# A change to a kernel

A Trainium2 kernel in raw Bass. Each change is traced through the code before it is run; then its result is given, and at the end why.

## The inputs

From the reference program:

~~~python
kernel_name = 'mk_conv_seq_d2_conv_nchw512_6e242d'
~~~

The reference program's inputs, by name, type and shape:

~~~text
x: float32 [2, 512, 48, 48]
L0_conv_gn_w: float32 [512]
L0_conv_gn_b: float32 [512]
L0_conv_qkv_w: float32 [1536, 512]
L0_conv_qkv_b: float32 [1536]
L0_conv_proj_w: float32 [512, 512]
L0_conv_proj_b: float32 [512]
L1_conv_Wq: float32 [576, 512]
L1_conv_Wk: float32 [576, 512]
L1_conv_Wv: float32 [512, 512]
L1_conv_Wout: float32 [512, 512]
L1_conv_bout: float32 [512]
~~~

## The kernel

This version passes the check below. Parts that the changes do not touch are left out, as marked.

~~~python
from contextlib import ExitStack
import concourse.bass as bass
from concourse import mybir
F32 = mybir.dt.float32
ALU = mybir.AluOpType
ACT = mybir.ActivationFunctionType
AX = mybir.AxisListType
P = 128
SIDE = 48
B, C, HW = 2, 512, SIDE * SIDE
T = B * HW
CT = C // P
D = 64
PAIRS = C // (2 * D)
GROUP = C // 32
CH = 384
NCH = T // CH
TT = CH // P
KT = HW // P
JB = HW // CH
KC = KT // 3
NB = B * PAIRS * JB
SCALE = float(D) ** -0.5
GN_EPS = 1e-5
NORM_STEPS = 10
SHIFT_DVE = 208
SHIFT_LAG, EXP_LAG, PAIR_LAG, PV_LAG = 8, 9, 11, 11
TURN_AT, BROADCAST_AT = 0, 1
PV_COPY_AT, DEN_TURN_AT, DEN_SPREAD_AT, STORE_AT = 4, 3, 4, 4
def is_block(t, *numbers):
    return isinstance(t, int) and t in numbers
def sb_(ctx, nc, name, shape, dt=F32):
    return ctx.enter_context(nc.sbuf_tensor(name, shape, dt))
def norm_buffers(ctx, nc, psum, x_sb, par, gmat):
    N = B * CT
    gn = {"x": x_sb, "par": par, "gmat": gmat, "mean": psum[:, 6, 0:N], "pvar": psum[:, 7, 0:N],
          "stats": sb_(ctx, nc, "gn_stats", [P, N, JB, 6]), "mv": sb_(ctx, nc, "gn_mv", [P, N, 2])}
    for name in ("dif", "var", "sd", "rstd", "tmp", "scale", "shift"):
        gn[name] = sb_(ctx, nc, f"gn_{name}", [P, N])
    for name in ("parts_done", "tiles_done", "mean_mm", "dev_done", "var_mm", "var_done", "root_done", "step"):
        gn[name + "_sem"] = ctx.enter_context(nc.semaphore(name))
    gn["x_in"] = [ctx.enter_context(nc.semaphore(f"x_in{n}")) for n in range(N)]
    return gn
def norm_part(nc, dve, gn, n, j):
    b, c = divmod(n, CT)
    if j == 0:
        dve.wait_ge(gn["x_in"][n], 16)
    nc.vector.bn_stats(gn["stats"][:, n, j, :], gn["x"][:, c, b * HW + j * CH:b * HW + (j + 1) * CH])\
        .then_inc(gn["parts_done_sem"], 1)
def norm_tiles(nc, dve, gn, b):
    dve.wait_ge(gn["parts_done_sem"], CT * JB * (b + 1))
    for n in range(b * CT, (b + 1) * CT):
        nc.vector.bn_aggr(gn["mv"][:, n, :], gn["stats"][:, n, :, :]).then_inc(gn["tiles_done_sem"], 1)
def norm_mean(nc, pe, gn, b):
    s = slice(b * CT, (b + 1) * CT)
    pe.wait_ge(gn["tiles_done_sem"], CT * (b + 1))
    nc.tensor.matmul(gn["mean"][:, s], gn["gmat"], gn["mv"][:, s, 0], start=True, stop=True)\
        .then_inc(gn["mean_mm_sem"], 1)
def norm_variance(nc, pe, gn, b):
    s = slice(b * CT, (b + 1) * CT)
    pe.wait_ge(gn["dev_done_sem"], b + 1)
    nc.tensor.matmul(gn["pvar"][:, s], gn["gmat"], gn["var"][:, s], start=True, stop=True)\
        .then_inc(gn["var_mm_sem"], 1)
def norm_root(nc, act, gn, b):
    s = slice(b * CT, (b + 1) * CT)
    act.wait_ge(gn["var_done_sem"], b + 1)
    nc.scalar.activation(gn["sd"][:, s], gn["var"][:, s], ACT.Sqrt).then_inc(gn["root_done_sem"], 1)
# ... lines 68 to 73 left out
    def in_turn(ins):
        done[0] += 1
        ins.then_inc(step, 1)
        dve.wait_ge(step, done[0])
# ... lines 78 to 91 left out
    in_turn(nc.vector.tensor_tensor(scale, rs, gn["par"]["gn_w"], ALU.mult))
    in_turn(nc.vector.tensor_tensor(tmp, scale, mean, ALU.mult))
    in_turn(nc.vector.tensor_tensor(shift, gn["par"]["gn_b"], tmp, ALU.subtract))
    assert done[0] == (b + 1) * NORM_STEPS
def first_norm_stage(nc, gn, x_d, small, weights, w_in):
    with ExitStack() as ctx:
        small_in = ctx.enter_context(nc.semaphore("small_in"))
        block = ctx.enter_context(nc.Block())
        @block.sync
        def _(sp):
            def load_x(n):
                b, c = divmod(n, CT)
                sp.dma_start(gn["x"][:, c, b * HW:(b + 1) * HW],
                             x_d[c * P:(c + 1) * P, b * HW:(b + 1) * HW]).then_inc(gn["x_in"][n], 16)
            for n in range(CT):
                load_x(n)
                if n == 0:
                    for dst, src in small:
                        sp.dma_start(dst, src).then_inc(small_in, 16)
            for n, (dst, src) in enumerate(weights):
                sp.dma_start(dst, src).then_inc(w_in[n], 16)
            for n in range(CT, B * CT):
                load_x(n)
        @block.tensor
        def _(pe):
            pe.wait_ge(small_in, 16 * len(small))
            norm_mean(nc, pe, gn, 0)
            norm_variance(nc, pe, gn, 0)
        @block.scalar
        def _(act):
            norm_root(nc, act, gn, 0)
        @block.vector
        def _(dve):
            for n in range(CT):
                for j in range(JB):
                    norm_part(nc, dve, gn, n, j)
            norm_tiles(nc, dve, gn, 0)
            norm_scale(nc, dve, gn, 0)
def out_projection(nc, bank, w, att):
    for c in range(CT):
        mm = nc.tensor.matmul(bank, w[c], att[:, c, :], start=(c == 0), stop=(c == CT - 1))
    return mm
def qkv_stage(nc, name, psum, bufs, weights, w_in, qkv, norm=None, out_proj=None):
    with ExitStack() as ctx:
        def sem(n):
            return ctx.enter_context(nc.semaphore(f"{name}_{n}"))
# ... lines 138 to 154 left out
        MT = 2 * CT
        def qk_bank(m):
            return psum[:, m % 4, 0:CH]
        def v_bank(p, tt):
            return psum[:, 4 + (TT * p + tt) % 2, 0:C]
        def out_bank(m):
            return psum[:, 6 + m % 2, 0:CH]
        def tokens(i):
            return bass.ds(i * CH, CH)
        def pairs_of_chunks(engine, pair):
            pair(0, False)
            with engine.Fori(1, NCH // 2 - 1) as it:
                pair(it, False)
            pair(NCH // 2 - 1, True)
        def add_embedding(engine, m):
            rows = bufs["emb_parts"][:, m, 0:SIDE].unsqueeze(2).broadcast_to([P, SIDE, SIDE])
            cols = bufs["emb_parts"][:, m, SIDE:2 * SIDE].unsqueeze(1).broadcast_to([P, SIDE, SIDE])
            return engine.tensor_tensor(bufs["emb_table"][:, m, :].rearrange("p (h w) -> p h w", h=SIDE),
                                        rows, cols, ALU.add)
        @block.sync
        def _(sp):
            def load_att(i, p):
                sp.dma_start(att[p][:, :, :], out_proj["att"].rearrange("(c p) t -> p c t", p=P)[:, :, tokens(i)])\
                    .then_inc(att_in[p], 16)
            def load_res(i, p):
                sp.dma_start(res[p][:, :, :], out_proj["res"].rearrange("(c p) t -> p c t", p=P)[:, :, tokens(i)])\
                    .then_inc(res_in[p], 16)
            for dst, src, signal in weights:
                sp.dma_start(dst, src).then_inc(signal, 16)
            if out_proj:
                load_att(1, 1)
                load_res(1, 1)
            def pair(it, last):
                for p in range(2):
                    i = 2 * it + p
                    if out_proj:
                        if not last:
                            sp.wait_ge(out_mm, CT * (i + 1))
                            load_att(i + 2, p)
                        sp.wait_ge(xc_ready, CT * (i + 1))
                        if not last:
                            load_res(i + 2, p)
                        sp.dma_start(out_proj["dst"].rearrange("(c p) t -> p c t", p=P)[:, :, tokens(i)],
                                     xc[p][:, :, :]).then_inc(x_stored[p], 16)
                    for half, stored in ((0, q_stored), (1, k_stored)):
                        sp.wait_ge(qk_out, MT * i + CT * (half + 1))
                        sp.dma_start(qkv["qk"].rearrange("m p t -> p m t")[:, half * CT:(half + 1) * CT, tokens(i)],
                                     qk[half][:, :, :]).then_inc(stored, 16)
                    sp.wait_ge(v_done, TT * (i + 1))
                    sp.dma_start(qkv["v"][tokens(i), :].rearrange("(a p) d -> p a d", p=P),
                                 vo[p][:, :, :]).then_inc(v_stored[p], 16)
            pairs_of_chunks(sp, pair)
            for p in range(2):
                if out_proj:
                    sp.wait_ge(x_stored[p], 16 * (NCH // 2))
                sp.wait_ge(v_stored[p], 16 * (NCH // 2))
            sp.wait_ge(q_stored, 16 * NCH)
            sp.wait_ge(k_stored, 16 * NCH)
        @block.tensor
        def _(pe):
            def out_tiles(i, p):
                pe.wait_ge(att_in[p], 16 * (i // 2 + 1))
                for m in range(CT):
                    if m >= 2:
                        pe.wait_ge(xc_ready, CT * i + m - 1)
                    elif m == 0 and not is_block(i, 0):
                        pe.wait_ge(xc_ready, CT * i)
                    w = [out_proj["w"][:, c, m * P:(m + 1) * P] for c in range(CT)]
                    out_projection(nc, out_bank(m), w, att[p]).then_inc(out_mm, 1)
            if emb:
                pe.wait_ge(w_in[emb["w_at"]], 16)
                pe.wait_ge(w_in[emb["x_at"]], 16)
                for m in range(MT):
                    mm = nc.tensor.matmul(psum[:, 4 + m // 4, (m % 4) * P:(m % 4) * P + 2 * SIDE],
                                          emb["w"][:, m * P:(m + 1) * P], emb["x"][:, :], start=True, stop=True)
                mm.then_inc(emb_mm, 1)
            if out_proj:
                pe.wait_ge(w_in[out_proj["w_at"]], 16)
                out_tiles(0, 0)
            pe.wait_ge(w_in[qkv["w_at"]], 16)
            def pair(it, last):
                for p in range(2):
                    i = 2 * it + p
                    pe.wait_ge(xc_ready, CT * (i + 1))
                    for m in range(MT):
                        if m >= 4:
                            pe.wait_ge(qk_out, MT * i + m - 3)
                        elif m == 0 and not is_block(i, 0):
                            pe.wait_ge(qk_out, MT * i)
                        for c in range(CT):
                            mm = nc.tensor.matmul(qk_bank(m), qkv["w"][:, c, m * P:(m + 1) * P], xc[p][:, c, :],
                                                  start=(c == 0), stop=(c == CT - 1))
                        mm.then_inc(qk_mm, 1)
                    if norm and is_block(i, 1):
                        norm_mean(nc, pe, norm, 1)
                    if out_proj and not (last and p == 1):
                        out_tiles(i + 1, 1 - p)
                    if is_block(i, 0):
                        pe.wait_ge(w_in[qkv["wv_at"]], 16)
                        if emb:
                            pe.wait_ge(emb_copied, 1)
                    for tt in range(TT):
                        if tt >= 2:
                            pe.wait_ge(v_done, TT * i + tt - 1)
                        elif tt == 0 and not is_block(i, 0):
                            pe.wait_ge(v_done, TT * i)
                        for c in range(CT):
                            mm = nc.tensor.matmul(v_bank(p, tt), xc[p][:, c, tt * P:(tt + 1) * P], qkv["wv"][:, c, :],
                                                  start=(c == 0), stop=(c == CT - 1))
                        mm.then_inc(v_mm, 1)
                        if norm and is_block(i, 1) and tt == 0:
                            norm_variance(nc, pe, norm, 1)
            pairs_of_chunks(pe, pair)
        @block.scalar
        def _(act):
            if emb:
                act.wait_ge(emb_mm, 1)
                nc.scalar.activation(bufs["emb_parts"][:, :, :].rearrange("p (a m) t -> p a m t", a=2),
                                     psum[:, 4:6, :].rearrange("p a (m t) -> p a m t", m=4)[:, :, :, 0:2 * SIDE],
                                     ACT.Copy).then_inc(emb_copied, 1)
            def pair(it, last):
                for p in range(2):
                    i = 2 * it + p
                    for m in range(MT):
                        half, mt = divmod(m, CT)
                        if mt == 0 and not is_block(i, 0):
                            act.wait_ge((q_stored, k_stored)[half], 16 * i)
                        act.wait_ge(qk_mm, MT * i + m + 1)
                        nc.scalar.activation(qk[half][:, mt, :], qk_bank(m), ACT.Identity, bias=bias[:, m:m + 1])\
                            .then_inc(qk_out, 1)
                    if norm and is_block(i, 1):
                        norm_root(nc, act, norm, 1)
            if not emb:
                pairs_of_chunks(act, pair)
        @block.gpsimd
        def _(pool):
            if emb:
                pool.wait_ge(emb_copied, 1)
                for m in range(1, MT, 2):
                    add_embedding(nc.gpsimd, m).then_inc(emb_pool, 1)
# ... lines 295 to 334 left out
                                .then_inc(qk_out, 1)
                        if norm and is_block(i, 1):
                            for k in range(m * CT * JB // MT, (m + 1) * CT * JB // MT):
                                norm_part(nc, dve, norm, CT + k // JB, k % JB)
                    if norm and is_block(i, 1):
                        norm_tiles(nc, dve, norm, 1)
                    if not (last and p == 1):
                        input_chunk(i + 1, 1 - p)
                    if norm and is_block(i, 1):
                        norm_scale(nc, dve, norm, 1)
                    for tt in range(TT):
                        if tt == 0 and not is_block(i, 0, 1):
                            dve.wait_ge(v_stored[p], 16 * it)
                        dve.wait_ge(v_mm, TT * i + tt + 1)
                        if bv is not None and is_block(i, 0):
                            dve.wait_ge(w_in[qkv["bv_at"]], 16)
                        if bv is not None:
                            d = nc.vector.tensor_tensor(vo[p][:, tt, :], v_bank(p, tt), bv[:, :], ALU.add)
                        else:
                            d = nc.vector.tensor_copy(vo[p][:, tt, :], v_bank(p, tt))
                        d.then_inc(v_done, 1)
            def emb_of(i, m):
                return bufs["emb_table"][:, m, bass.ds(i % JB * CH, CH)]
            pairs_of_chunks(dve, pair)
def output_stage(nc, name, psum, bufs, early, bias, att_d, res_d, out_d):
    with ExitStack() as ctx:
        def sem(n):
            return ctx.enter_context(nc.semaphore(f"{name}_{n}"))
        xc, att, res = bufs["xc"], bufs["att"], bufs["res"]
        w, w_in = early["w"], early["w_in"]
        att_in = [early["att_in"], sem("att_in1")]
        res_in = [early["res_in"], sem("res_in1")]
        out_mm, summed = sem("out_mm"), sem("summed")
        stored = [sem(f"stored{p}") for p in range(2)]
        block = ctx.enter_context(nc.Block())
        def rows(d, i):
            return d.rearrange("(c p) t -> p c t", p=P)[:, :, bass.ds(i * CH, CH)]
        def bank(p, m):
            return psum[:, CT * p + m, 0:CH]
        @block.sync
        def _(sp):
            sp.dma_start(att[1][:, :, :], rows(att_d, 1)).then_inc(att_in[1], 16)
            sp.dma_start(res[1][:, :, :], rows(res_d, 1)).then_inc(res_in[1], 16)
            with sp.Fori(0, NCH // 2 - 1) as it:
                for p in range(2):
                    i = 2 * it + p
                    sp.wait_ge(out_mm, CT * (i + 1))
                    sp.dma_start(att[p][:, :, :], rows(att_d, i + 2)).then_inc(att_in[p], 16)
                    sp.wait_ge(summed, CT * (i + 1))
                    sp.dma_start(res[p][:, :, :], rows(res_d, i + 2)).then_inc(res_in[p], 16)
        @block.scalar
        def _(act):
            with act.Fori(0, NCH // 2) as it:
                for p in range(2):
                    act.wait_ge(summed, CT * (2 * it + p + 1))
                    act.dma_start(rows(out_d, 2 * it + p), xc[p][:, :, :]).then_inc(stored[p], 16)
            for p in range(2):
                act.wait_ge(stored[p], 16 * (NCH // 2))
        @block.tensor
        def _(pe):
            pe.wait_ge(w_in, 16)
            def pair(it):
                for p in range(2):
                    i = 2 * it + p
                    pe.wait_ge(att_in[p], 16 * (it + 1))
                    if not is_block(i, 0, 1):
                        pe.wait_ge(summed, CT * (i - 1))
                    for m in range(CT):
                        out_projection(nc, bank(p, m), [w[:, c, m * P:(m + 1) * P] for c in range(CT)], att[p])\
                            .then_inc(out_mm, 1)
            pair(0)
            with pe.Fori(1, NCH // 2) as it:
                pair(it)
        @block.vector
        def _(dve):
            def pair(it):
                for p in range(2):
                    i = 2 * it + p
                    dve.wait_ge(res_in[p], 16 * (it + 1))
                    if not is_block(i, 0, 1):
                        dve.wait_ge(stored[p], 16 * it)
                    for m in range(CT):
                        dve.wait_ge(out_mm, CT * i + m + 1)
                        nc.vector.scalar_tensor_tensor(out=xc[p][:, m, :], in0=bank(p, m), scalar=bias[:, m:m + 1],
                                                       in1=res[p][:, m, :], op0=ALU.add, op1=ALU.add)\
                            .then_inc(summed, 1)
            pair(0)
            with dve.Fori(1, NCH // 2) as it:
                pair(it)
def attention_stage(nc, name, psum, bufs, qk_d, v_d, att_d, next_loads):
    with ExitStack() as ctx:
        def sem(n):
            return ctx.enter_context(nc.semaphore(f"{name}_{n}"))
        kst, qst, vst, prob = bufs["kst"], bufs["qst"], bufs["vst"], bufs["prob"]
        run, fold, mx, mcol = bufs["run"], bufs["fold"], bufs["mx"], bufs["mcol"]
        den, dsum, dcol, dwide = bufs["den"], bufs["dsum"], bufs["dcol"], bufs["dwide"]
        pvr, ob, two_tiles = bufs["pvr"], bufs["ob"], bufs["two_tiles"]
        ones, ident = bufs["ones"], bufs["ident"]
        q_in = [sem(f"q_in{p}") for p in range(2)]
        k_in = [sem(f"k_in{c}") for c in range(KC)]
        v_in = [sem(f"v_in{c}") for c in range(KC)]
        scored = sem("scored")
        copied = sem("copied")
        maxed = sem("maxed")
        folded = sem("folded")
        turned = sem("turned")
        reduced = sem("reduced")
        broadcast = sem("broadcast")
        mx_ready = sem("mx_ready")
        dve_shifted, pool_shifted = sem("dve_shifted"), sem("pool_shifted")
        exp_done = sem("exp_done")
        paired = sem("paired")
        weighed, pv_done = sem("weighed"), sem("pv_done")
        den_copied, pv_copied = sem("den_copied"), sem("pv_copied")
        den_turned, den_summed, inverted = sem("den_turned"), sem("den_summed"), sem("inverted")
        widened, spread = sem("widened"), sem("spread")
        normed = sem("normed")
        stored = [sem(f"stored{p}") for p in range(2)]
        block = ctx.enter_context(nc.Block())
        def slot(t, s):
            return KT * t + s + 1
        def scored_count(g):
            return 2 * KT + g
        def pv_count(t, c):
            return 2 * KC + KC * t + c + 1
        def maxed_count(t, s):
            return (KT - 2) * t + s - 1
        def group(t, c):
            return KC * t + c + 1
        def before(t, n):
            return isinstance(t, int) and t < n
        def live(t):
            return not isinstance(t, int) or 0 <= t < NB
        def last(t):
            return isinstance(t, int) and t == NB - 1
        def s_banks(k):
            return psum[:, 2 * k:2 * k + 2, :]
        pv_bank = psum[:, 6, 0:CH]
        den_bank = psum[:, 7, 0:CH]
        def behind(t, par, c, lag):
            d = (lag - c + KC - 1) // KC
            return t - d, (par + d) % 2, c - lag + d * KC
        def shift_part(engine, par, c, q0, q1):
            x = prob[par][:, :, 3 * c:3 * c + 3, q0:q1]
            m = mx[par][:, :, q0:q1].unsqueeze(2).broadcast_to([P, 2, 3, q1 - q0])
            return engine.tensor_tensor(x, x, m, ALU.subtract)
        def blocks(engine, body):
            for t in range(4):
                body(t, t % 2)
            with engine.Fori(0, (NB - 4) // 2) as it:
                for p in range(2):
                    body(2 * it + 4 + p, p)
            for t in range(NB, NB + 3):
                body(t, t % 2)
        @block.sync
        def _(sp):
            with sp.Fori(0, B) as b, sp.Fori(0, PAIRS) as hp:
                pair = b * PAIRS + hp
                for j in range(JB):
                    t = pair * JB + j
                    sp.wait_ge(scored, scored_count(slot(t - 2, KT - 1)))
                    sp.dma_start(
                        qst[j % 2][:, :],
                        qk_d[bass.ds(hp, 1), :, bass.ds(b * HW + j * CH, CH)].rearrange("m p t -> p (m t)"))\
                        .then_inc(q_in[j % 2], 16)
                    if j == 0:
                        for c in range(KC):
                            sp.wait_ge(scored, scored_count(slot(t - 1, 3 * c + 2)))
                            sp.dma_start(
                                kst[:, c * CH:(c + 1) * CH],
                                qk_d[bass.ds(PAIRS + hp, 1), :, bass.ds(b * HW + c * CH, CH)]
                                .rearrange("m p t -> p (m t)")).then_inc(k_in[c], 16)
                    if j == 1:
                        for c in range(KC):
                            sp.wait_ge(pv_done, pv_count(t - 2, c))
                            sp.dma_start(
                                vst[:, 3 * c:3 * c + 3, :],
                                v_d[bass.ds(b * HW + c * CH, CH), bass.ds(hp * P, P)]
                                .rearrange("(a p) d -> p a d", p=P)).then_inc(v_in[c], 16)
            for p in range(2):
                sp.wait_ge(stored[p], 16 * (NB // (2 * B)))
            for dst, src, signal in next_loads:
                sp.dma_start(dst, src).then_inc(signal, 16)
        @block.tensor
        def _(pe):
            pe.sem_inc(scored, 2 * KT)
            pe.sem_inc(pv_done, 2 * KC)
            def bank_free(t, c, k):
                if c > 0 or not before(t, 1):
                    pe.wait_ge(copied, slot(t, 3 * (c - 1) + k) if live(t) else slot(NB - 1, KT - 1))
                if c == BROADCAST_AT + 1 and not before(t, 1) and live(t - 1):
                    pe.wait_ge(mx_ready, 3 * (t - 1) + k + 1)
                if c > BROADCAST_AT + 1 and not live(t) and live(t - 1):
                    pe.wait_ge(mx_ready, 3 * t)
            def spare_free(t, c):
                if c == DEN_TURN_AT + 1 and not before(t, 3) and live(t - 3):
                    pe.wait_ge(den_summed, 2 * (t - 2))
                if c == DEN_SPREAD_AT + 1 and not before(t, 3) and live(t - 3):
                    pe.wait_ge(normed, 3 * (t - 2))
            def turn(t):
                pe.wait_ge(folded, t + 1)
                for e in range(2):
                    for r in range(3):
                        mm = nc.tensor.transpose(psum[:, 2 * r + e, CH:512], fold[:, e, r * P:(r + 1) * P], ident)
                mm.then_inc(turned, 1)
            def broadcast_max(t):
                pe.wait_ge(reduced, 3 * (t + 1))
                for e in range(2):
                    for r in range(3):
                        mm = nc.tensor.transpose(psum[:, 2 * r + e, CH:512],
                                                 mcol[:, e, r:r + 1].broadcast_to([P, P]), ident)
                mm.then_inc(broadcast, 1)
            def turn_den(t):
                pe.wait_ge(den_copied, t + 1)
                for r in range(3):
                    mm = nc.tensor.transpose(psum[:, 3 + r, CH:512], den[:, r * P:(r + 1) * P], ident)
                mm.then_inc(den_turned, 1)
            def spread_den(t):
                pe.wait_ge(widened, t + 1)
                for r in range(3):
                    mm = nc.tensor.transpose(psum[:, 2 * r, CH:512], dwide[:, r, :], ident)
                mm.then_inc(spread, 1)
            def scores(t, par, c, k):
                if c == 0 and k == 0:
                    pe.wait_ge(q_in[par], 16 * (t // 2 + 1))
                if k == 0:
                    pe.wait_ge(k_in[c], 16 * (t // JB + 1))
                for e in range(2):
                    rows = slice(e * D, (e + 1) * D)
                    mm = nc.tensor.matmul(psum[:, 2 * k + e, 0:CH], kst[rows, (3 * c + k) * P:(3 * c + k + 1) * P],
                                          qst[par][rows, :], start=True, stop=True, tile_position=(e * D, 0))
                mm.then_inc(scored, 1)
            def weigh(t, par, c):
                if c == 0 and not before(t, 1):
                    pe.wait_ge(pv_copied, t)
                pe.wait_ge(v_in[c], 16 * (t // JB + 1))
                pe.wait_ge(exp_done, 2 * group(t, c))
                for kt in range(3 * c, 3 * c + 3):
                    for d in range(0, P, 32):
                        mm = nc.tensor.matmul(psum[d:d + 32, 6, 0:CH], vst[:, kt, d:d + 32],
                                              prob[par][:, d // D, kt, :], start=(kt == 0), stop=(kt == KT - 1),
                                              tile_position=(0, d))
                if c == KC - 1:
                    mm.then_inc(weighed, 1)
            def add_keys(t, par, c):
                if c == 0 and not before(t, 1):
                    pe.wait_ge(den_copied, t)
                if last(t):
                    rounds = [[prob[par][:, e, 3 * c + i, :] for e in range(2) for i in tiles] for tiles in ((0, 1), (2,))]
                else:
                    pe.wait_ge(paired, group(t, c))
                    rounds = [[x for e in range(2) for x in (two_tiles[c % 2][:, e, :], prob[par][:, e, 3 * c + 2, :])]]
                for n, tiles in enumerate(rounds):
                    for i, tile in enumerate(tiles):
                        r = i * P // len(tiles)
                        mm = nc.tensor.matmul(psum[r:r + 32, 7, 0:CH], ones[:, :], tile, start=(c == 0 and n == 0),
                                              stop=(c == KC - 1 and (n == len(rounds) - 1 or r % D > 0)), tile_position=(0, r))
                mm.then_inc(pv_done, 1)
            def body(t, par):
                for c in range(KC):
                    spare_free(t, c)
                    if c == BROADCAST_AT and not before(t, 1) and live(t - 1):
                        bank_free(t, c, 2)
                        broadcast_max(t - 1)
                    if c == DEN_TURN_AT and not before(t, 3) and live(t - 3):
                        bank_free(t, c, 2)
                        turn_den(t - 3)
                    if c == DEN_SPREAD_AT and not before(t, 3) and live(t - 3):
                        bank_free(t, c, 2)
                        spread_den(t - 3)
                    if live(t):
                        for k in range(3):
                            bank_free(t, c, k)
                            scores(t, par, c, k)
                    if c == TURN_AT and not before(t, 1) and live(t - 1):
                        bank_free(t, c, 2)
                        turn(t - 1)
                    tv, pv, cv = behind(t, par, c, PV_LAG)
                    if live(tv):
                        weigh(tv, pv, cv)
                        add_keys(tv, pv, cv)
            blocks(pe, body)
        @block.scalar
        def _(act):
            def copy(t, par, s):
                c, k = divmod(s, 3)
                if s < 2:
                    act.wait_ge(scored, scored_count(slot(t, s)))
                else:
                    act.wait_ge(maxed, maxed_count(t, s))
                if c == TURN_AT and not before(t, 1):
                    act.wait_ge(reduced, 3 * (t - 1) + k + 1)
                if not before(t, 2):
                    act.wait_ge(pv_done, pv_count(t - 2, c))
                nc.scalar.activation(prob[par][:, :, s, :], s_banks(k)[:, :, 0:CH], ACT.Copy).then_inc(copied, 1)
            def copy_max(t, par, r):
                if r == 0:
                    act.wait_ge(broadcast, t + 1)
                    if not before(t, 2):
                        act.wait_ge(dve_shifted, group(t - 2, KC - 1))
                        act.wait_ge(pool_shifted, group(t - 2, KC - 1))
                nc.scalar.activation(mx[par][:, :, r * P:(r + 1) * P], s_banks(r)[:, :, CH:512], ACT.Copy)\
                    .then_inc(mx_ready, 1)
            def exponential(t, par, c, e):
                act.wait_ge(dve_shifted, group(t, c))
                if not last(t):
                    act.wait_ge(pool_shifted, group(t, c))
                x = prob[par][:, e, 3 * c:3 * c + 3, :]
                nc.scalar.activation(x, x, ACT.Exp, scale=SCALE).then_inc(exp_done, 1)
            def copy_weighted(t):
                act.wait_ge(weighed, t + 1)
                if not before(t, 1):
                    act.wait_ge(normed, 3 * t)
                nc.scalar.activation(pvr[:, :], pv_bank, ACT.Copy).then_inc(pv_copied, 1)
            def copy_den(t):
                act.wait_ge(pv_done, pv_count(t, KC - 1))
                if not before(t, 1):
                    act.wait_ge(den_turned, t)
                nc.scalar.activation(den[:, :], den_bank, ACT.Copy).then_inc(den_copied, 1)
            def widen(t):
                act.wait_ge(inverted, t + 1)
                if not before(t, 1):
                    act.wait_ge(spread, t)
                nc.scalar.activation(dwide.rearrange("p r (e i) -> p r e i", e=2),
                                     dcol[:, :, :].unsqueeze(3).broadcast_to([P, 3, 2, D]), ACT.Copy)\
                    .then_inc(widened, 1)
            def store(t, par):
                pair = t // JB
                pair_row, j_off = (pair % PAIRS) * P, (pair // PAIRS) * HW + (t % JB) * CH
                act.wait_ge(normed, 3 * (t + 1))
                act.dma_start(att_d[bass.ds(pair_row, P), bass.ds(j_off, CH)], ob[par][:, :])\
                    .then_inc(stored[par], 16)
            def body(t, par):
                for c in range(KC):
                    te, pe_, ce = behind(t, par, c, EXP_LAG)
                    for k in range(3):
                        if k == 2 and c == DEN_TURN_AT and not before(t, 3) and live(t - 3):
                            widen(t - 3)
                        if live(t):
                            copy(t, par, 3 * c + k)
                        if c == BROADCAST_AT and not before(t, 1) and live(t - 1):
                            copy_max(t - 1, 1 - par, k)
                    for e in range(2):
                        if live(te):
                            exponential(te, pe_, ce, e)
                        if e == 0 and c == PV_COPY_AT and not before(t, 2) and live(t - 2):
                            copy_weighted(t - 2)
                    if c == PV_COPY_AT and not before(t, 2) and live(t - 2):
                        copy_den(t - 2)
                    if c == STORE_AT and not before(t, 3) and live(t - 3):
                        store(t - 3, 1 - par)
            blocks(act, body)
            for p in range(2):
                act.wait_ge(stored[p], 16 * (NB // 2))
        @block.gpsimd
        def _(pool):
            def body(t, par):
                for c in range(KC):
                    if c == 0:
                        pool.wait_ge(mx_ready, 3 * (t + 1))
                    pool.wait_ge(copied, slot(t, 3 * c + 2))
                    pool.wait_ge(dve_shifted, group(t, c))
                    shift_part(nc.gpsimd, par, c, SHIFT_DVE, CH).then_inc(pool_shifted, 1)
            with pool.Fori(0, NB // 2 - 1) as it:
                for par in range(2):
                    body(2 * it + par, par)
            body(NB - 2, 0)
        @block.vector
        def _(dve):
            def reduce(t, r):
                dve.wait_ge(turned, t + 1)
                if not before(t, 1):
                    dve.wait_ge(broadcast, t)
                nc.vector.tensor_reduce(mcol[:, :, r], s_banks(r)[:, :, CH:512], AX.X, ALU.max).then_inc(reduced, 1)
            def maximum(t, par, s):
                r = run[s % 2]
                dve.wait_ge(scored, scored_count(slot(t, s)))
                if s < 4:
                    dve.wait_ge(copied, slot(t, s - 2))
                    if not before(t, 1):
                        dve.wait_ge(folded, t)
                    other = prob[par][:, :, s - 2, :]
                else:
                    dve.wait_ge(maxed, maxed_count(t, s - 2))
                    other = r[:, :, :]
                nc.vector.tensor_tensor(r[:, :, :], s_banks(s % 3)[:, :, 0:CH], other, ALU.max).then_inc(maxed, 1)
            def fold_slots(t):
                dve.wait_ge(maxed, maxed_count(t, KT - 1))
                if not before(t, 1):
                    dve.wait_ge(turned, t)
                nc.vector.tensor_tensor(fold[:, :, :], run[0][:, :, :], run[1][:, :, :], ALU.max).then_inc(folded, 1)
            def pair_tiles(t, par, c):
                dve.wait_ge(exp_done, 2 * group(t, c))
                if c >= 2 or not before(t, 1):
                    dve.wait_ge(pv_done, pv_count(t, c - 2))
                nc.vector.tensor_tensor(two_tiles[c % 2][:, :, :], prob[par][:, :, 3 * c, :],
                                        prob[par][:, :, 3 * c + 1, :], ALU.add).then_inc(paired, 1)
            def shift(t, par, c):
                if c == 0:
                    dve.wait_ge(mx_ready, 3 * (t + 1))
                dve.wait_ge(copied, slot(t, 3 * c + 2))
                shift_part(nc.vector, par, c, 0, CH if last(t) else SHIFT_DVE).then_inc(dve_shifted, 1)
            def sum_den(t, k):
                parts = slice(0, 1) if k == 1 else slice(1, 3)
                dve.wait_ge(den_turned, t + 1)
                if live(t + 3):
                    dve.wait_ge(scored, scored_count(slot(t + 3, 3 * DEN_TURN_AT + k)))
                if not before(t, 1):
                    dve.wait_ge(inverted, t)
                groups = psum[:, 3:6, CH:512].rearrange("p r (e o i) -> p r e o i", e=2, o=2)[:, parts, :, :, 0]
                nc.vector.tensor_reduce(dsum[:, parts, :], groups, AX.X, ALU.add).then_inc(den_summed, 1)
            def invert(t):
                dve.wait_ge(den_summed, 2 * (t + 1))
                if not before(t, 1):
                    dve.wait_ge(widened, t)
                nc.vector.reciprocal(dcol[:, :, :], dsum[:, :, :]).then_inc(inverted, 1)
            def norm(t, par, r):
                q = slice(r * P, (r + 1) * P)
                dve.wait_ge(spread, t + 1)
                if live(t + 3):
                    dve.wait_ge(scored, scored_count(slot(t + 3, 3 * DEN_SPREAD_AT + r)))
                dve.wait_ge(pv_copied, t + 1)
                if not before(t, 2):
                    dve.wait_ge(stored[par], 16 * (t // 2))
                nc.vector.tensor_tensor(ob[par][:, q], psum[:, 2 * r, CH:512], pvr[:, q], ALU.mult).then_inc(normed, 1)
            def body(t, par):
                for c in range(KC):
                    tp, pp, cp = behind(t, par, c, PAIR_LAG)
                    if live(tp) and not last(tp):
                        pair_tiles(tp, pp, cp)
                    for k in range(3):
                        if c == TURN_AT and not before(t, 1) and live(t - 1):
                            reduce(t - 1, k)
                        if c == DEN_TURN_AT and k > 0 and not before(t, 3) and live(t - 3):
                            sum_den(t - 3, k)
                            if k == 2:
                                invert(t - 3)
                        if c == DEN_SPREAD_AT and not before(t, 3) and live(t - 3):
                            norm(t - 3, 1 - par, k)
                        if 3 * c + k >= 2 and live(t):
                            maximum(t, par, 3 * c + k)
                    if c == KC - 1 and live(t):
                        fold_slots(t)
                    ts, ps, cs = behind(t, par, c, SHIFT_LAG)
                    if live(ts):
                        shift(ts, ps, cs)
            blocks(dve, body)
def program(nc, x, params, qkv_w, qkv_bv, proj_w, w1, w1v, w1e, wout, emb, consts, out):
    def dram(name, shape, dt=F32):
        return nc.dram_tensor(name, shape, dt, kind="Internal").ap()
    qk_d = dram("qk_scratch", (2 * CT, P, T))
    v_d = dram("v_scratch", (T, C))
    att_d = dram("att_scratch", (C, T))
    h_d = dram("h_scratch", (C, T))
    with ExitStack() as ctx:
        const_sb = sb_(ctx, nc, "const_sb", [P, 32 + 2 * P])
        par_sb = sb_(ctx, nc, "par_sb", [P, 2 * CT + 2 * CT + CT + CT])
        ones, gmat, ident = const_sb[:, 0:32], const_sb[:, 32:32 + P], const_sb[:, 32 + P:32 + 2 * P]
        par = {"gn_w": par_sb[:, 0:CT], "gn_b": par_sb[:, CT:2 * CT], "qkv_b": par_sb[:, 2 * CT:4 * CT],
               "proj_b": par_sb[:, 4 * CT:5 * CT], "bout": par_sb[:, 5 * CT:6 * CT]}
        def weights(w):
            return w.rearrange("(c p) n -> p c n", p=P)
        def chunk_bufs(c2, stage, early, qkv):
            def two(name, shape):
                return [sb_(c2, nc, f"{name}{i}_{stage}", shape) for i in range(2)]
            def second(name):
                return sb_(c2, nc, f"{name}1_{stage}", [P, CT, CH])
            return {"xc": two("xc", [P, CT, CH]),
                    "att": [early["att"], second("attc")] if early else None,
                    "res": [early["res"], second("resc")] if early else None,
                    "qk": two("qk", [P, CT, CH]) if qkv else None,
                    "vo": two("vo", [P, TT, C]) if qkv else None}
        def rows(d, i):
            return d.rearrange("(c p) t -> p c t", p=P)[:, :, i * CH:(i + 1) * CH]
        def early_loads(c1, stage, w, res_d):
            early = {"w": sb_(c1, nc, f"wo_{stage}", [P, CT, C]), "att": sb_(c1, nc, f"attc0_{stage}", [P, CT, CH]),
                     "res": sb_(c1, nc, f"resc0_{stage}", [P, CT, CH])}
            for signal in ("w_in", "att_in", "res_in"):
                early[signal] = c1.enter_context(nc.semaphore(f"{signal}_{stage}"))
            return early, [(early["w"][:, :, :], weights(w), early["w_in"]),
                           (early["att"][:, :, :], rows(att_d, 0), early["att_in"]),
                           (early["res"][:, :, :], rows(res_d, 0), early["res_in"])]
        def attention(layer, next_loads):
            with ExitStack() as c2:
                psum = c2.enter_context(nc.psum_tensor(f"psum_att{layer}", [P, 8, 512], F32))
                def two(name, shape, dt=F32):
                    return [sb_(c2, nc, f"{name}{i}_{layer}", shape, dt) for i in range(2)]
                bufs = {"kst": sb_(c2, nc, f"kst_{layer}", [P, HW]), "qst": two("qst", [P, CH]),
                        "vst": sb_(c2, nc, f"vst_{layer}", [P, KT, P]), "prob": two("prob", [P, 2, KT, CH]),
                        "run": two("run", [P, 2, CH]), "fold": sb_(c2, nc, f"fold_{layer}", [P, 2, CH]),
                        "mx": two("mx", [P, 2, CH]), "mcol": sb_(c2, nc, f"mcol_{layer}", [P, 2, 3]),
                        "den": sb_(c2, nc, f"den_{layer}", [P, CH]), "dsum": sb_(c2, nc, f"dsum_{layer}", [P, 3, 2]),
                        "dcol": sb_(c2, nc, f"dcol_{layer}", [P, 3, 2]),
                        "dwide": sb_(c2, nc, f"dwide_{layer}", [P, 3, P]), "pvr": sb_(c2, nc, f"pvr_{layer}", [P, CH]),
                        "ob": two("ob", [P, CH]), "two_tiles": two("two_tiles", [P, 2, CH]),
                        "ones": ones, "ident": ident}
                attention_stage(nc, f"att{layer}", psum, bufs, qk_d, v_d, att_d, next_loads)
        def semaphores(c1, stage, n):
            return [c1.enter_context(nc.semaphore(f"w_in{i}_{stage}")) for i in range(n)]
        with ExitStack() as c1:
            x_sb = sb_(c1, nc, "x_sb", [P, CT, T])
            wq = sb_(c1, nc, "wq0", [P, CT, 3 * C])
            bv = sb_(c1, nc, "bv0", [P, C])
            psum = c1.enter_context(nc.psum_tensor("psum_0", [P, 8, 512], F32))
            gn = norm_buffers(c1, nc, psum, x_sb, par, gmat)
            w = weights(qkv_w)
            w_in = semaphores(c1, "l0", 3)
            first_norm_stage(nc, gn, x, [(const_sb[:, :], consts), (par_sb[:, :], params)],
                             [(wq[:, :, 0:2 * C], w[:, :, 0:2 * C]), (wq[:, :, 2 * C:3 * C], w[:, :, 2 * C:3 * C]),
                              (bv[:, :], qkv_bv.partition_broadcast(P))], w_in)
            qkv_stage(nc, "l0", psum, chunk_bufs(c1, "l0", None, True), [], w_in,
                      {"w": wq[:, :, 0:2 * C], "w_at": 0, "wv": wq[:, :, 2 * C:3 * C], "wv_at": 1,
                       "bias": par["qkv_b"], "bv": bv, "bv_at": 2, "emb": None, "qk": qk_d, "v": v_d}, norm=gn)
        with ExitStack() as c1:
            early, loads = early_loads(c1, "l1", proj_w, x)
            we = sb_(c1, nc, "we1", [P, 2 * C])
            em = sb_(c1, nc, "em1", [P, 2 * SIDE])
            we_in, em_in, wq_in, wv_in = semaphores(c1, "l1", 4)
            attention(0, [(we[:, :], w1e, we_in), (em[:, :], emb, em_in)] + loads)
            wq = sb_(c1, nc, "wq1", [P, CT, 2 * C])
            wv = sb_(c1, nc, "wv1", [P, CT, C])
            bufs = chunk_bufs(c1, "l1", early, True)
            bufs["emb_parts"] = sb_(c1, nc, "emb_parts", [P, 2 * CT, 2 * SIDE])
            bufs["emb_table"] = sb_(c1, nc, "emb_table", [P, 2 * CT, HW])
            psum = c1.enter_context(nc.psum_tensor("psum_1", [P, 8, 512], F32))
            qkv_stage(nc, "l1", psum, bufs,
                      [(wq[:, :, :], weights(w1), wq_in), (wv[:, :, :], weights(w1v), wv_in)],
                      [we_in, em_in, early["w_in"], wq_in, wv_in],
                      {"w": wq, "w_at": 3, "wv": wv, "wv_at": 4, "bias": None, "bv": None,
                       "emb": {"w": we, "w_at": 0, "x": em, "x_at": 1}, "qk": qk_d, "v": v_d},
                      out_proj={"w": early["w"], "w_at": 2, "bias": par["proj_b"], "att": att_d, "res": x,
                                "dst": h_d, "early": early})
        with ExitStack() as c1:
            early, loads = early_loads(c1, "l2", wout, h_d)
            attention(1, loads)
            psum = c1.enter_context(nc.psum_tensor("psum_2", [P, 8, 512], F32))
            output_stage(nc, "l2", psum, chunk_bufs(c1, "l2", early, False), early, par["bout"], att_d, h_d, out)
def position_embedding(np):
    f = np.float32
    n, side = 16, SIDE
    lx = np.log2(np.maximum(np.arange(side * n), 1).astype(f))
    lx[0] = -2.0
    lx = lx.reshape(side, n).T * np.arange(1, n + 1, dtype=f)[:, None]
    freq = np.stack([np.cos(lx), np.sin(lx)], 1).reshape(2 * n, side)
    xx = np.arange(0, n * side, dtype=f).reshape(side, n).T
    th = (np.arange(n, dtype=f) + f(0.5))[:, None] * xx / f(side * n) * f(6.283185307179586)
    time = np.stack([np.cos(th), np.sin(th)], 1).reshape(2 * n, side)
    e = np.zeros((P, 2 * side), f)
    e[0:2 * n, 0:side] = freq
    e[2 * n:4 * n, side:] = time
    return e
def constants(np):
    f = np.float32
    g = np.kron(np.eye(P // GROUP, dtype=f), np.full((GROUP, GROUP), 1.0 / GROUP, f))
    return np.ascontiguousarray(np.concatenate([np.ones((P, 32), f), g, np.eye(P, dtype=f)], 1))
def kernel(x, L0_conv_gn_w, L0_conv_gn_b, L0_conv_qkv_w, L0_conv_qkv_b, L0_conv_proj_w, L0_conv_proj_b,
           L1_conv_Wq, L1_conv_Wk, L1_conv_Wv, L1_conv_Wout, L1_conv_bout):
    import numpy as np
    import concourse.bacc as bacc
    from concourse.bass_utils import run_bass_kernel_spmd
    def cols(v):
        return np.asarray(v).reshape(-1, P).T
    qkv_w = np.asarray(L0_conv_qkv_w).reshape(8, D, 3, C).transpose(3, 2, 0, 1).reshape(C, 3 * C)
    qkv_b = np.asarray(L0_conv_qkv_b).reshape(8, D, 3).transpose(2, 0, 1).reshape(3 * C)
    wqk = np.concatenate([np.asarray(L1_conv_Wq), np.asarray(L1_conv_Wk)], 1)
    we = np.zeros((P, 2 * C), np.float32)
    we[0:D] = wqk[C:C + D]
    arrays = {
        "x": np.asarray(x).transpose(1, 0, 2, 3).reshape(C, T),
        "params": np.concatenate([cols(L0_conv_gn_w), cols(L0_conv_gn_b), cols(qkv_b[0:2 * C]),
                                  cols(L0_conv_proj_b), cols(L1_conv_bout)], 1),
        "qkv_w": qkv_w,
        "qkv_bv": qkv_b[2 * C:3 * C],
        "proj_w": np.asarray(L0_conv_proj_w).T,
        "w1": wqk[0:C], "w1v": np.asarray(L1_conv_Wv), "w1e": we,
        "wout": np.asarray(L1_conv_Wout),
        "emb": position_embedding(np),
        "consts": constants(np),
    }
    nc = bacc.Bacc("TRN2", target_bir_lowering=False, num_devices=1)
    arrays = {f"in_{k}": np.ascontiguousarray(v) for k, v in arrays.items()}
    ins = {k[3:]: nc.dram_tensor(k, v.shape, F32, kind="ExternalInput").ap() for k, v in arrays.items()}
    out = nc.dram_tensor("out_y", (C, T), F32, kind="ExternalOutput").ap()
    program(nc, **ins, out=out)
    r = run_bass_kernel_spmd(nc, [arrays], core_ids=[0])
    y = np.asarray(r.results[0]["out_y"])
    return np.ascontiguousarray(y.reshape(C, B, 48, 48).transpose(1, 0, 2, 3))
~~~

## The check

Each version is built for the chip and then run in the instruction-level simulator with its race detector on. The run must end, and the outputs must be finite and agree with the reference within bounds. A version can fail by a data race, a semaphore race, a deadlock, NaN or inf, wrong values, a read of memory that it has not written, or a refusal by the build. The simulator fills memory that was never written with NaN and refuses most reads of bytes that still belong to an earlier tile.

## Change 1, to the kernel above

~~~diff
--- before.py
+++ after.py
@@ -522,6 +522,8 @@
             def bank_free(t, c, k):
                 if c > 0 or not before(t, 1):
                     pe.wait_ge(copied, slot(t, 3 * (c - 1) + k) if live(t) else slot(NB - 1, KT - 1))
+                if c == TURN_AT + 1 and not before(t, 1) and live(t - 1):
+                    pe.wait_ge(reduced, 3 * (t - 1) + k + 1)
                 if c == BROADCAST_AT + 1 and not before(t, 1) and live(t - 1):
                     pe.wait_ge(mx_ready, 3 * (t - 1) + k + 1)
                 if c > BROADCAST_AT + 1 and not live(t) and live(t - 1):
@@ -537,10 +539,11 @@
                     for r in range(3):
                         mm = nc.tensor.transpose(psum[:, 2 * r + e, CH:512], fold[:, e, r * P:(r + 1) * P], ident)
                 mm.then_inc(turned, 1)
-            def broadcast_max(t):
-                pe.wait_ge(reduced, 3 * (t + 1))
-                for e in range(2):
-                    for r in range(3):
+            def broadcast_max(t, c):
+                for r in range(3):
+                    bank_free(t + 1, c, r)
+                    pe.wait_ge(reduced, 3 * t + r + 1)
+                    for e in range(2):
                         mm = nc.tensor.transpose(psum[:, 2 * r + e, CH:512],
                                                  mcol[:, e, r:r + 1].broadcast_to([P, P]), ident)
                 mm.then_inc(broadcast, 1)
@@ -594,8 +597,7 @@
                 for c in range(KC):
                     spare_free(t, c)
                     if c == BROADCAST_AT and not before(t, 1) and live(t - 1):
-                        bank_free(t, c, 2)
-                        broadcast_max(t - 1)
+                        broadcast_max(t - 1, c)
                     if c == DEN_TURN_AT and not before(t, 3) and live(t - 3):
                         bank_free(t, c, 2)
                         turn_den(t - 3)
@@ -623,7 +625,7 @@
                 else:
                     act.wait_ge(maxed, maxed_count(t, s))
                 if c == TURN_AT and not before(t, 1):
-                    act.wait_ge(reduced, 3 * (t - 1) + k + 1)
+                    act.wait_ge(turned, t)
                 if not before(t, 2):
                     act.wait_ge(pv_done, pv_count(t - 2, c))
                 nc.scalar.activation(prob[par][:, :, s, :], s_banks(k)[:, :, 0:CH], ACT.Copy).then_inc(copied, 1)
~~~

### Trace

1. The hunks in order.
- Hunk 1, `bank_free`: adds a PE wait on `reduced` at `c == TURN_AT + 1`, which is c = 1, value `3 * (t - 1) + k + 1`.
- Hunk 2, `broadcast_max(t, c)`: loops r outside, e inside; per r calls `bank_free(t + 1, c, r)` and waits `reduced >= 3 * t + r + 1`; writes `psum[:, 2 * r + e, CH:512]`, reads `mcol[:, e, r]`; one `broadcast` increment at the end.
- Hunk 3, PE `body`: drops `bank_free(t, c, 2)` at c = 1 and calls `broadcast_max(t - 1, c)`.
- Hunk 4, ScalarE `copy`: at c = 0 the wait `reduced >= 3 * (t - 1) + k + 1` becomes `turned >= t`.

2. Constants. KT = 18, KC = 6, JB = 6, NB = 2·4·6 = 48, `slot(t, s)` = 18t + s + 1, `scored_count(g)` = 36 + g, `maxed_count(t, s)` = 16t + s − 1. `s_banks(k)` is banks 2k and 2k+1; scores fill columns 0:384, `turn` and `broadcast_max` fill 384:512 of banks 0 to 5. PE in body(T), c = 0: `scores` k = 0, 1, 2, then `bank_free(t, c, 2)`, then `turn(T - 1)`, whose last transpose raises `turned` to T.

3. Hunks 1 to 3, the counts. `reduced` rises by 3 per block: DVE `reduce(t - 1, k)` runs at `c == TURN_AT` for T = 1..48, giving 3(T−1)+k+1. At T = 1, c = 1 the PE waits for `copied` ≥ slot(1, r) = 19, 20, 21 and `reduced` ≥ 1, 2, 3. At T = 20: `copied` 361..363, `reduced` 58..60. At T = 48, `live(t)` is false, so `copied` ≥ slot(47, 17) = 864, the total, and `reduced` 142..144, total 144. Inside the `Fori`, `t + 1` is an expression and `before`, `live` treat it as before. Every value is reachable.

4. Can the PE waits form a cycle? `broadcast_max` r waits on `copy(T, r)` and `reduce(T - 1, r)`. `reduce` needs `turned >= T` and `broadcast >= T - 1`, both issued earlier on the PE. `copy(T, 0)`, `copy(T, 1)` need `scored` and `turned`; `copy(T, 2)` needs `maxed`, from `maximum(T, 2)`, which needs `copied` ≥ slot(T, 0). All of these come from PE work at c = 0. In `scores` at c = 1, the `mx_ready` wait sits under `c == BROADCAST_AT + 1` = 2, so it does not enter here. No cycle appears.

5. Is the per-r broadcast safe? Transposes r write banks 2r, 2r+1 and read `mcol[:, e, r]`. `reduce(T - 1, r)` writes `mcol[:, :, r]` and reads those banks; the wait `reduced >= 3 * t + r + 1` orders both. ScalarE's read of those banks is covered by `copied` ≥ slot(T, r). DVE's `maximum(T, 2)` reads banks 4, 5; `copy(T, 2)` waits `maxed` for it, and r = 2 waits for that copy. While r = 0 writes banks 0, 1, other engines may be on banks 2 to 5 only: `maximum(T, 3)` on banks 0, 1 waits for `scored` of slot(T, 3), issued after the broadcast. The single increment on the last transpose is sound, since the Trainium skill, TensorE: Matmul & The Clock Gate, states that matmuls complete in program order. `copy_max` waits `broadcast >= t + 1`, and the next `reduce` waits `broadcast >= t` before rewriting `mcol`. This part holds.

6. Hunk 4: what did the removed wait order? At T ≥ 1, c = 0, ScalarE runs
`nc.scalar.activation(prob[par][:, :, s, :], s_banks(k)[:, :, 0:CH], ACT.Copy)`, a read of banks 2k, 2k+1 on all 128 partitions. DVE runs
`nc.vector.tensor_reduce(mcol[:, :, r], s_banks(r)[:, :, CH:512], AX.X, ALU.max)`, a read of the same banks at other columns. The old wait put `copy(T, k)` after `reduce(T - 1, k)`, and through `turned` also after `turn`. The new wait `turned >= t` keeps the order against the PE's writes in `turn(T - 1)`. Does another line keep the copy apart from the reduce?

7. T = 1, k = 0. `copy(1, 1, 0)` waits `scored` ≥ 36 + 19 = 55 and `turned` ≥ 1; the `pv_done` wait is skipped as `before(1, 2)`. `reduce(0, 0)` waits `turned` ≥ 1 only; the `broadcast` wait is skipped. Ahead of the copy on ScalarE are the copies of block 0, since `exponential` at lag 9 is not live in body(0): `behind(0, 0, 5, 9)` gives d = 1, block −1. Ahead of the reduce on DVE are `fold_slots(0)` and nothing live for `shift` or `pair_tiles`. `turn(0)` itself waited for `folded` ≥ 1 and `copied` ≥ slot(1, −1) = 18, so both engines are idle at their waits. The one increment of `turned` releases both onto banks 0, 1 together. No wait links them: DVE's first wait on `copied` for block 1 is in `maximum(1, 1, 2)`, after all three reduces.

8. k = 1 and k = 2. `copy(1, 1, 1)` waits `scored` ≥ 56 and `turned` ≥ 1; `reduce(0, 1)` waits `turned` ≥ 1. Both read banks 2, 3, again unordered. `copy(1, 1, 2)` waits `maxed` ≥ maxed_count(1, 2) = 17; `maximum(1, 1, 2)` follows `reduce(0, 2)` in the DVE's FIFO queue, though this pair lost its direct wait too. It comes later than the first two pairs in any case.

9. Middle and last trips. T = 20: `copy` adds `pv_done` ≥ pv_count(18, 0) = 12 + 108 + 1 = 121, a PE event from body(19), which tells nothing about `reduce(19, k)`. `reduce(19, 0)` waits `turned` ≥ 20, `broadcast` ≥ 19. The pair stays unordered for T = 1..47. At T = 48 no copy runs.

10. Do two reads count? The Trainium skill, PSUM — Partial Sum Buffer, states that two engines on one bank and quadrant at once raise a collision error, that ScalarE-read with VectorE-read is included, and that disjoint columns of the bank collide as well. Both accesses span all four quadrants. The passing code avoids such overlap throughout: `copy` for s ≥ 2 waits `maxed` although both `maximum` and `copy` only read the bank. The new `reduced` wait in `bank_free` protects PE writes only and does not reach ScalarE.

11. Semaphores and build. `turned` has a single incrementer, the PE, and gains one more waiter. No new operand, shape or buffer appears. The lines left out belong to the norm and qkv stages, which the change does not touch.

12. Weighing. The PE hunks are closed by the `copied` and `reduced` waits. The ScalarE hunk leaves `copy(T, k)` and `reduce(T - 1, k)` on banks 2k, 2k+1 with nothing between them, on every schedule, first at T = 1, k = 0 of the first attention stage. The simulator's values would be unaffected, as both are reads, so the remaining doubt is whether its detector flags a read-read bank conflict. The forecast is a PSUM bank conflict reported as a data race.

Verdict before the run: it fails with a data race (chance of passing: 22 in 100).

### Result

The version failed with a data race.

~~~text
PsumBankConflict: PSUM bank conflict (core 0): Activation READ(psum_att0) and the earlier DVE READ(psum_att0) both use PSUM bank 0, partitions 0-31, and nothing orders them: the earlier instruction is DVE instruction #182 and engine Activation is only synchronized with DVE instructions through #181.
Prior Instruction I-3805 : DVE TensorReduce wait:S[att0_turned]>=1 out=[dt.float32@mcol_0_set:[[6, 128], [3, 2]]] in=[dt.float32@psum_att0_set+384:[[4096, 128], [512, 2], [1, 128]]] op=AluOpType.max axis=AxisListType.X  update:S[att0_reduced]++1
Current Instruction I-2849 : ACT Activation wait:S[att0_turned]>=1 out=[dt.float32@prob1_0_set:[[13824, 128], [6912, 2], [1, 384]]] in=[dt.float32@psum_att0_set:[[4096, 128], [512, 2], [1, 384]], 0, 1, 0] func=ActivationFunctionType.Copy  update:S[att0_copied]++1
~~~

## Trying a fix

Step 7 found this fault: DVE #182 is `reduce(0, 0)` and the current Activation `copy(1, 1, 0)`, both released by `att0_turned` ≥ 1 onto bank 0. `copy` must wait for `reduced` again; making `reduce` wait for `copy(T, 2)` would deadlock against `maximum(T, 2)`.

~~~diff
--- before.py
+++ after.py
@@ -626,5 +626,5 @@
                     act.wait_ge(maxed, maxed_count(t, s))
                 if c == TURN_AT and not before(t, 1):
-                    act.wait_ge(turned, t)
+                    act.wait_ge(reduced, 3 * (t - 1) + k + 1)
                 if not before(t, 2):
                     act.wait_ge(pv_done, pv_count(t - 2, c))
~~~

Each `copy(T, k)` follows `reduce(T - 1, k)`, which itself waited for `turned`, so all three bank pairs are ordered and no cycle forms. The per-r broadcast stays. Its new risk is `mcol`: transposes of column 0 read elements 0 and 3 while `reduce` may write 1 and 4. They are disjoint, but a detector working on spans would object. The passing shifts already interleave disjoint strided parts of `prob`, so that risk is small. Chance of passing: 91 in 100.

The patched version passed the check.

The pass confirms that the restored wait cures the reported pair in the simulator; the patched version was not run on a chip. It takes back hunk 4 alone and gives up the overlap of copy and reduce. "`copy` must wait for `reduced` again" is too strong: `reduce(T - 1, 0)` and `reduce(T - 1, 1)` could wait for the copies on their banks instead. The forecast's `mcol` risk did not show. No run tested a PE hunk alone.

## Why change 1 failed

In the passing kernel the line `act.wait_ge(reduced, 3 * (t - 1) + k + 1)` in `copy` protected ScalarE's read by holding it behind VectorE's read of the same banks.

The deciding rule comes from the Trainium skill, PSUM — Partial Sum Buffer: two engines must not use one bank and quadrant at once, even when both read and the columns are disjoint.

A chip would be harmed when the two reads overlap (not run): that page reports status 1004 and mostly wrong data for colliding readers.

The trace in hindsight. The forecast before the first run was right. Step 7 decided it, and step 10 supplied the rule. The counts hold on recount (55, 18, 17, 121, 864, 144).

Step 4 is too narrow in "All of these come from PE work at c = 0". `broadcast >= T - 1` comes from c = 1 of body(T−1), and from T = 2 on the copies also wait for `pv_done`, which `add_keys(T - 2, ...)` raises at c = 5 of body(T−1). Both are earlier PE work, so its conclusion stands.

Step 12 overstates for k = 2: "with nothing between them". There `copy(1, 1, 2)` waits `maxed` ≥ 17, raised by `maximum(1, 1, 2)`, which the DVE issues after `reduce(0, 2)`, as step 8 itself recorded. Whether that pair would be flagged is not run.

The result settles the doubt of step 12: the detector flags a read against a read. The failing run stopped at this pair. The patched version keeps the PE hunks of steps 3 to 5 and passes, which agrees with those steps for the hunks together. In it the `reduced` wait that hunk 1 adds to `bank_free` orders nothing new while `live(t)` holds, since the `copied` wait above it already counts a copy that waited for that `reduce`. No step rested on left-out lines.

To carry over. When a wait before a PSUM read is moved to an earlier semaphore, list every access by another engine to that bank and quadrant that the old wait ordered, and check that the new wait or another one still orders it. Reads at disjoint columns count, so ordering against the PE's write alone is not enough.
